# A change to a kernel

A Trainium2 kernel in raw Bass. Each change is traced through the code before it is run; then its result is given, and at the end why.

## The inputs

From the reference program:

~~~python
kernel_name = 'mk_gnn_preln_d1_gnn_r8_38d407'
_drawn_inputs = setup_inputs
def setup_inputs(seed: int=0):
    np.random.seed(seed)
    _w = jnp.asarray
    def _rec_inputs():
        import jax
        import jax.numpy as jnp
        _gk = jax.random.key(seed)
        x = -0.0001006 + 1 * jax.random.normal(jax.random.fold_in(_gk, 1), (6250, 96), jnp.float32)
        _s = jax.random.randint(jax.random.fold_in(_gk, 2), (50000,), 0, 6250, jnp.int32)
        _d = jax.random.randint(jax.random.fold_in(_gk, 3), (50000,), 0, 6250, jnp.int32)
        _loop = jnp.arange(6250, dtype=jnp.int32)
        src = jnp.concatenate([_s, _d, _loop])
        dst = jnp.concatenate([_d, _s, _loop])
        _o = jnp.argsort(dst, stable=True)
        src = src[_o]
        dst = dst[_o]
        edge_attr_96 = 5.93493e-05 + 1.00006 * jax.random.normal(jax.random.fold_in(_gk, 11), (106250, 96), jnp.float32)
        return (x, src, dst, edge_attr_96)
    x, src, dst, edge_attr_96 = _rec_inputs()
    def _L0_gnn_setup():
        import jax, jax.numpy as jnp
        import numpy as np
        N_NODES = 6250
        N_EDGES = 100000
        NIN = 96
        NOUT = 96
        key = jax.random.key(seed)
        ks = jax.random.split(key, 10)
        s = 1.0 / np.sqrt(NIN)
        so = 1.0 / np.sqrt(NOUT)
        return {'x': jax.random.normal(ks[0], (N_NODES, NIN), dtype=jnp.float32), 'edge_index': jax.random.randint(ks[1], (2, N_EDGES), 0, N_NODES, dtype=jnp.int64), 'edge_attr': jax.random.normal(ks[2], (N_EDGES, NIN), dtype=jnp.float32), 'W_edge': jax.random.uniform(ks[3], (NIN, NIN), jnp.float32, -s, s), 'b_edge': jax.random.uniform(ks[4], (NIN,), jnp.float32, -s, s), 'eps': jnp.zeros((), dtype=jnp.float32), 'W1': jax.random.uniform(ks[5], (NOUT, NIN), jnp.float32, -s, s), 'b1': jax.random.uniform(ks[6], (NOUT,), jnp.float32, -s, s), 'W2': jax.random.uniform(ks[7], (NOUT, NOUT), jnp.float32, -so, so), 'b2': jax.random.uniform(ks[8], (NOUT,), jnp.float32, -so, so)}
    _L0_gnn_all = _L0_gnn_setup()
    _L0_gnn_in = {k: v for k, v in _L0_gnn_all.items() if k in ('W_edge', 'b_edge', 'eps', 'W1', 'b1', 'W2', 'b2')}
    del _L0_gnn_all
    return {'x': x, 'src': src, 'dst': dst, 'edge_attr_96': edge_attr_96, 'L0_gnn_W_edge': _L0_gnn_in['W_edge'], 'L0_gnn_b_edge': _L0_gnn_in['b_edge'], 'L0_gnn_eps': _L0_gnn_in['eps'], 'L0_gnn_W1': _L0_gnn_in['W1'], 'L0_gnn_b1': _L0_gnn_in['b1'], 'L0_gnn_W2': _L0_gnn_in['W2'], 'L0_gnn_b2': _L0_gnn_in['b2']}
def setup_inputs(seed=0):
    import zlib
    import numpy as np
    out = dict(_drawn_inputs(seed))
    spreads = {}
    factors = {'L0_gnn_b1': 6.168}
    for name, (base, spread) in spreads.items():
        noise = np.random.default_rng([zlib.crc32(name.encode()), seed]).standard_normal(out[name].shape)
        drawn = base * np.exp(spread * noise) if base else spread * noise
        out[name] = jnp.asarray(drawn.astype(out[name].dtype))
    for name, factor in factors.items():
        out[name] = (out[name] * factor).astype(out[name].dtype)
    return out
~~~

## The kernel

This version passes the check below. Lines that stand in the diff are not repeated here, as marked.

~~~python
from contextlib import ExitStack
import numpy as np
import concourse.bass as bass
from concourse import mybir
ALU = mybir.AluOpType
# ... lines 6 to 11 stand in the diff
HALF_TILES = 5
WINDOW = 128
# ... lines 14 to 50 stand in the diff
                       if i < len(halves[k])) for i in range(len(halves[g]))] for g in range(GROUPS)]
# ... lines 52 to 60 stand in the diff
        def sb(name, shape, dt=F32):
            return ctx.enter_context(nc.sbuf_tensor(name, shape, dt))
        def psum(name, shape, dt=F32):
            return ctx.enter_context(nc.psum_tensor(name, shape, dt))
        def sem(name):
            return ctx.enter_context(nc.semaphore(name))
        x_all = sb("x_all", [NP, COLS * D])
        h_all = sb("h_all", [NP, COLS * D])
        stats = sb("stats", [NP, COLS, 6])
        raw_stats = sb("raw_stats", [128, GROUP_TILES, 6])
        mean2 = sb("mean2", [128, COLS + GROUP_TILES])
        gap = sb("gap", [128, COLS + GROUP_TILES])
        spread2 = sb("spread2", [128, COLS + GROUP_TILES])
        std = sb("std", [128, COLS + GROUP_TILES])
        rstd = sb("rstd", [128, COLS + GROUP_TILES])
# ... lines 76 to 82 stand in the diff
        w1 = sb("w1", [D, D])
        b1_col = sb("b1_col", [D, 1])
        w2 = sb("w2", [D + 1, WINDOW])
        ident = sb("ident", [128, 128])
        iota_sb = sb("iota_sb", [128, WINDOW])
        dst_by_row = sb("dst_by_row", [BOUND_ROWS, dst_rows.shape[1]], I32)
        first_last = sb("first_last", [BOUND_ROWS, 2])
        bounds_f = sb("bounds_f", [128, 2 * BOUND_ROWS])
        bounds_i = sb("bounds_i", [1, 2 * BOUND_ROWS], I32)
        src_all = sb("src_all", [128, TILES + 1], I32)
        dst_all = sb("dst_all", [128, TILES + 1], I32)
# ... lines 94 to 111 stand in the diff
        dst_in = sem("dst_in")
        dst_rows_in = sem("dst_rows_in")
        weights_in = sem("weights_in")
        ident_made = sem("ident_made")
        iota_made = sem("iota_made")
        iota_copied = sem("iota_copied")
        ones_set = sem("ones_set")
        hidden_ones_set = sem("hidden_ones_set")
        dve_step = sem("dve_step")
        var_ready = sem("var_ready")
        std_done = sem("std_done")
        norm_ready = sem("norm_ready")
        h_done = sem("h_done")
        table_stored = sem("table_stored")
        raw_var_ready = sem("raw_var_ready")
        raw_std_done = sem("raw_std_done")
        raw_norm_ready = sem("raw_norm_ready")
        raw_h_done = sem("raw_h_done")
        bounds_min_max = sem("bounds_min_max")
        bounds_spread = sem("bounds_spread")
        bounds_ready = sem("bounds_ready")
        one_eps_set = sem("one_eps_set")
        h_turned = sem("h_turned")
        h_turned_copied = sem("h_turned_copied")
# ... lines 136 to 141 stand in the diff
        tail_gather_in = sem("tail_gather_in")
        tail_edge_done = sem("tail_edge_done")
        tail_added = sem("tail_added")
        tail_relu_done = sem("tail_relu_done")
        edge_done = sem("edge_done")
        added = sem("added")
        relu_done = sem("relu_done")
        select_made = sem("select_made")
        agg_done = sem("agg_done")
        agg_copied = sem("agg_copied")
        fold_done = sem("fold_done")
        acc_summed = sem("acc_summed")
        offsets_made = sem("offsets_made")
        acc_final = sem("acc_final")
        mlp_relu_done = sem("mlp_relu_done")
        mlp2_done = sem("mlp2_done")
        result_done = sem("result_done")
        stored = sem("stored")
        x_dram = x.rearrange("(p j) d -> p (j d)", p=NP)
# ... lines 161 to 175 stand in the diff
        def _(sp):
            sp.dma_start(src_all[:, 0:first_tiles], src_tiles[:, 0:first_tiles]).then_inc(src_first_in, 16)
            for c in range(LN_CHUNKS):
# ... lines 179 to 200 stand in the diff
                    sp.dma_start(out_dram[a:b, c, :], x_blocks[a:b, c, :]).then_inc(stored, 16)
            sp.wait_ge(stored, 16 * BLOCKS * len(spread))
        @block.gpsimd
        def _(pool):
            nc.gpsimd.memset(ident[:], 0.0).then_inc(ident_made, 1)
            pool.wait_ge(ident_made, 1)
# ... lines 207 to 212 stand in the diff
                tile = first_tile[g] + t
                nc.gpsimd.indirect_dma_start(
                    out=gathered[slot][:, t * D:(t + 1) * D], out_offset=None, in_=table,
                    in_offset=bass.IndirectOffsetOnAxis(ap=src_all[:, tile:tile + 1], axis=0),
                ).then_inc(gather_in[slot][half], 16)
            pool.wait_ge(src_first_in, 16)
            for g in range(RAW_GROUPS):
                for t in range(GROUP_TILES):
                    gather(x, g, t)
            pool.wait_ge(src_rest_in, 16)
            pool.wait_ge(table_stored, 16 * len(spread) * LN_CHUNKS)
            nc.gpsimd.indirect_dma_start(
                out=tail_gathered[:], out_offset=None, in_=h_table,
                in_offset=bass.IndirectOffsetOnAxis(ap=src_all[0:TAIL, TILES:TILES + 1], axis=0),
            ).then_inc(tail_gather_in, 16)
            for g in range(RAW_GROUPS, GROUPS):
                if g >= GATHER_RING:
                    pool.wait_ge(added, adds_to[g - GATHER_RING + 1])
                for t in range(sizes[g]):
                    gather(h_table, g, t)
        @block.scalar
        def _(act):
            act.dma_start(w_edge[0:D, :], w_edge_t).then_inc(weights_in, 16)
            act.dma_start(w_edge[D:D + 1, :], b_edge.rearrange("(a d) -> a d", a=1)).then_inc(weights_in, 16)
            act.dma_start(scale_eps[:], eps.rearrange("(a b) -> a b", a=1).broadcast_to((D, 1))).then_inc(weights_in, 16)
            act.dma_start(w1[:], w1_t).then_inc(weights_in, 16)
            act.dma_start(b1_col[:], b1.rearrange("(d a) -> d a", a=1)).then_inc(weights_in, 16)
            act.dma_start(w2[0:D, 0:D], w2_t).then_inc(weights_in, 16)
            act.dma_start(w2[D:D + 1, 0:D], b2.rearrange("(a d) -> a d", a=1)).then_inc(weights_in, 16)
# ... lines 242 to 248 stand in the diff
                nc.scalar.activation(std[0:NP, cols], spread2[0:NP, cols], ACT.Sqrt, bias=eps_col[0:NP, :],
                                     scale=1.0 / D).then_inc(std_done, 1)
                act.wait_ge(norm_ready, c + 1)
                for col in range(c * LN_COLS, (c + 1) * LN_COLS):
                    at = slice(col * D, (col + 1) * D)
                    last = nc.scalar.activation(h_all[:, at], x_all[:, at], ACT.Relu,
                                                bias=shift[0:NP, col:col + 1], scale=rstd[0:NP, col:col + 1])
                last.then_inc(h_done, 1)
# ... lines 257 to 265 stand in the diff
            base = COLS
            for g in range(GROUPS):
                if g < RAW_GROUPS:
                    act.wait_ge(raw_var_ready, g + 1)
                    nc.scalar.activation(std[:, base:base + GROUP_TILES], spread2[:, base:base + GROUP_TILES], ACT.Sqrt,
                                         bias=eps_col[:], scale=1.0 / D).then_inc(raw_std_done, 1)
                    act.wait_ge(raw_norm_ready, g + 1)
                    for t in range(GROUP_TILES):
                        tile = gathered[g][:, t * D:(t + 1) * D]
                        last = nc.scalar.activation(tile, tile, ACT.Relu, bias=shift[:, base + t:base + t + 1],
                                                    scale=rstd[:, base + t:base + t + 1])
# ... lines 277 to 283 stand in the diff
                    nc.scalar.activation(msg_tail[:], msg_tail[:], ACT.Relu).then_inc(tail_relu_done, 1)
                if BASE_FROM <= g < BASE_FROM + BASES:
                    if g == BASE_FROM:
                        act.wait_ge(one_eps_set, 1)
                    turned_copy(g - BASE_FROM)
            act.wait_ge(acc_final, 1)
            act.wait_ge(hidden_ones_set, 1)
            for c in range(BLOCKS):
                cols = slice(c * BLOCK, (c + 1) * BLOCK)
                nc.scalar.activation(hidden[0:D, cols], acc[:, cols], ACT.Relu,
                                     bias=b1_col[:, 0:1]).then_inc(mlp_relu_done, 1)
        @block.tensor
        def _(pe):
            def edge_features(g):
                pe.wait_ge(edges_in[g % EDGE_RING], 16 * (g // EDGE_RING + 1))
                for t in range(sizes[g]):
                    at = (t % HALF_TILES) * D
                    mm = pe.matmul(edge_ps[g % 2][t // HALF_TILES][:, at:at + D],
# ... lines 302 to 307 stand in the diff
            edge_features(1)
            pe.wait_ge(tail_in, 16)
            pe.wait_ge(iota_copied, 1)
            pe.matmul(tail_ps[0:TAIL, :], edge_tail_in[:], w_edge[:], start=True, stop=True).then_inc(tail_edge_done, 1)
# ... lines 312 to 318 stand in the diff
            pe.wait_ge(bounds_ready, 2)
            window = pe.alloc_register("pe_window")
            pe.reg_mov(window, 1)
            def sum_windows(g, tiles, first, last):
                with pe.Fori(first, last + 1, WINDOW):
# ... lines 324 to 366 stand in the diff
                    pe.wait_ge(result_done, c - 3)
                for i in range(RUN):
                    mm = pe.matmul(edge_ps[c % 2][c // 2 % 2][0:NP, i * D:i * D + WINDOW], hidden_nodes[:, c, i, :],
                                   w2[:], start=True, stop=True)
                mm.then_inc(mlp2_done, 1)
        @block.vector
        def _(dve):
            steps = [0]
            def ordered(instruction):
                steps[0] += 1
                instruction.then_inc(dve_step, 1)
                dve.wait_ge(dve_step, steps[0])
            nc.vector.memset(eps_col[:], LN_EPS)
            nc.vector.memset(w2[:, D:WINDOW], 0.0)
            for b in range(EDGE_RING):
                nc.vector.memset(edge_in[b][D:D + 1, :], 1.0)
            nc.vector.memset(edge_tail_in[D:D + 1, :], 1.0).then_inc(ones_set, 1)
            def combine(of, at, count, parts):
                cols = slice(at, at + count)
                nc.vector.tensor_tensor(gap[0:parts, cols], of[:, :, 1], of[:, :, 4], ALU.subtract)
                nc.vector.tensor_tensor(spread2[0:parts, cols], of[:, :, 2], of[:, :, 5], ALU.add)
                ordered(nc.vector.tensor_tensor(mean2[0:parts, cols], of[:, :, 1], of[:, :, 4], ALU.add))
                ordered(nc.vector.tensor_tensor(gap[0:parts, cols], gap[0:parts, cols], gap[0:parts, cols], ALU.mult))
                return nc.vector.scalar_tensor_tensor(spread2[0:parts, cols], gap[0:parts, cols], D / 4.0,
                                                      spread2[0:parts, cols], ALU.mult, ALU.add)
            def scale_and_shift(at, count, parts):
                cols = slice(at, at + count)
                ordered(nc.vector.reciprocal(rstd[0:parts, cols], std[0:parts, cols]))
                return nc.vector.scalar_tensor_tensor(shift[0:parts, cols], mean2[0:parts, cols], -0.5,
                                                      rstd[0:parts, cols], ALU.mult, ALU.mult)
            for c in range(LN_CHUNKS):
                dve.wait_ge(x_in[c], 16 * len(spread))
                for col in range(c * LN_COLS, (c + 1) * LN_COLS):
                    last = nc.vector.bn_stats(stats[:, col, :], x_all[:, col * D:(col + 1) * D])
                ordered(last)
                combine(stats[:, c * LN_COLS:(c + 1) * LN_COLS, :], c * LN_COLS, LN_COLS, NP).then_inc(var_ready, 1)
                if c >= 1:
                    dve.wait_ge(std_done, c)
                    scale_and_shift((c - 1) * LN_COLS, LN_COLS, NP).then_inc(norm_ready, 1)
            dve.wait_ge(std_done, LN_CHUNKS)
            scale_and_shift((LN_CHUNKS - 1) * LN_COLS, LN_COLS, NP).then_inc(norm_ready, 1)
            nc.vector.memset(acc[:], 0.0).then_inc(acc_summed, 1)
            dve.wait_ge(dst_rows_in, 16)
            nc.vector.tensor_reduce(first_last[:, 0:1], dst_by_row[:], AX.X, ALU.min).then_inc(bounds_min_max, 1)
            nc.vector.tensor_reduce(first_last[:, 1:2], dst_by_row[:], AX.X, ALU.max).then_inc(bounds_min_max, 1)
# ... lines 412 to 459 stand in the diff
                first = dve.value_load(bounds_i[0:1, g:g + 1], min_val=0, max_val=N - 1)
                last_dst = dve.value_load(bounds_i[0:1, BOUND_ROWS + g:BOUND_ROWS + g + 1], min_val=0, max_val=N - 1)
                if g < RAW_GROUPS:
                    if g >= 1:
                        dve.wait_ge(raw_h_done, g)
                    for t in range(GROUP_TILES):
                        dve.wait_ge(gather_in[slot][t // HALF_TILES], 16 * gathers_to[g][t // HALF_TILES])
                        last = nc.vector.bn_stats(raw_stats[:, t, :], gathered[slot][:, t * D:(t + 1) * D])
                    ordered(last)
                    combine(raw_stats[:], base_col, GROUP_TILES, 128).then_inc(raw_var_ready, 1)
# ... lines 470 to 475 stand in the diff
                    nc.vector.tensor_tensor(msg[g % 2][:, t0 * D:t1 * D], edge_ps[g % 2][i][:, 0:(t1 - t0) * D],
                                            gathered[slot][:, t0 * D:t1 * D], ALU.add).then_inc(added, 1)
                if g == RAW_GROUPS:
                    dve.wait_ge(tail_edge_done, 1)
# ... lines 480 to 489 stand in the diff
            nc.vector.memset(eps_col[:], 0.0).then_inc(acc_final, 1)
            dve.wait_ge(x_again_in, 16 * len(spread))
            for c in range(BLOCKS):
                dve.wait_ge(mlp2_done, c + 1)
                nc.vector.tensor_tensor(x_blocks[:, c, :], x_blocks[:, c, :], edge_ps[c % 2][c // 2 % 2][0:NP, 0:RUN * D],
                                        ALU.add).then_inc(result_done, 1)
def kernel(x, src, dst, edge_attr_96, L0_gnn_W_edge, L0_gnn_b_edge, L0_gnn_eps, L0_gnn_W1, L0_gnn_b1, L0_gnn_W2,
           L0_gnn_b2):
    import concourse.bacc as bacc
# ... lines 499 to 517 stand in the diff
        "b_edge": np.asarray(L0_gnn_b_edge),
        "eps": np.asarray(L0_gnn_eps).reshape(1),
        "w1_t": np.asarray(L0_gnn_W1).T,
        "b1": np.asarray(L0_gnn_b1),
        "w2_t": np.asarray(L0_gnn_W2).T,
        "b2": np.asarray(L0_gnn_b2),
    }
    nc = bacc.Bacc("TRN2", target_bir_lowering=False, num_devices=1)
    arrays, args = {}, {}
    for name, a in laid_out.items():
        a = np.ascontiguousarray(a)
        arrays[f"{name}_dram"] = a
        args[name] = nc.dram_tensor(f"{name}_dram", a.shape, mybir.dt.from_np(a.dtype), kind="ExternalInput").ap()
    out = nc.dram_tensor("out_dram", x.shape, F32, kind="ExternalOutput").ap()
    gnn_layer(nc, out=out, **args)
    result = run_bass_kernel_spmd(nc, [arrays], core_ids=[0])
    return result.results[0]["out_dram"]
~~~

## The check

Each version is built for the chip and then run in the instruction-level simulator with its race detector on. The run must end, and the outputs must be finite and agree with the reference within bounds. A version can fail by a data race, a semaphore race, a deadlock, NaN or inf, wrong values, a read of memory that it has not written, or a refusal by the build. The simulator fills memory that was never written with NaN and refuses most reads of bytes that still belong to an earlier tile.

## Change 1, to the kernel above

~~~diff
--- before.py
+++ after.py
@@ -6,6 +6,7 @@
 ACT = mybir.ActivationFunctionType
 F32 = mybir.dt.float32
 I32 = mybir.dt.int32
+BF16 = mybir.dt.bfloat16
 AX = mybir.AxisListType
 EDGE_TILE = 128
 GROUP_TILES = 10
@@ -14,37 +15,47 @@
 BANK = 512
 LN_EPS = 1e-5
 RAW_GROUPS = 3
-LAST_TILES = 5
+LAST_TILES = 6
+PE_FROM = 7
+PE_AHEAD = 3
+SRC_CHUNK = 17
+SPLITS = 3
 GATHER_RING = 5
 EDGE_RING = 3
 NODE_PARTS = 125
 NODE_RUN = 5
 LN_COLS = 10
-BASE_COLS = 4
+BASE_COLS = 3
 BASE_FROM = 2
-BOUND_ROWS = 96
+BOUND_ROWS = 80
 def engine_spread(parts):
     whole = parts - parts % 16
     return [(0, whole)] + ([(whole, parts)] if whole < parts else [])
 def group_sizes(tiles):
-    ends = 2 * LAST_TILES
-    whole = (tiles - ends) // GROUP_TILES
-    return [GROUP_TILES] * whole + [LAST_TILES] * ((tiles - whole * GROUP_TILES) // LAST_TILES)
-def gnn_layer(nc, x, edge_t, src_tiles, dst_tiles, dst_rows, w_edge_t, b_edge,
+    rest = tiles - 2 * LAST_TILES - PE_FROM * GROUP_TILES
+    paired = rest // (GROUP_TILES + 1)
+    assert paired * (GROUP_TILES + 1) == rest
+    return [(GROUP_TILES, 0)] * PE_FROM + [(GROUP_TILES, 1)] * paired + [(LAST_TILES, 0)] * 2
+def gnn_layer(nc, x, edge_t, src_tiles, pe_src, dst_tiles, dst_rows, w_edge_t, b_edge,
               eps, w1_t, b1, w2_t, b2, out):
     N, D = x.shape
     E = edge_t.shape[1]
     TILES, TAIL = E // EDGE_TILE, E % EDGE_TILE
-    sizes = group_sizes(TILES)
+    pairs = group_sizes(TILES)
+    sizes = [by_pool for by_pool, _ in pairs]
+    tiles_of = [by_pool + by_pe for by_pool, by_pe in pairs]
+    pe_index = [sum(by_pe for _, by_pe in pairs[:g]) if pairs[g][1] else None for g in range(len(pairs))]
+    PE_TILES = sum(by_pe for _, by_pe in pairs)
     GROUPS = len(sizes)
     LAST = GROUPS - 1
-    GE = GROUP_TILES * EDGE_TILE
+    MOST = max(tiles_of)
+    GE = MOST * EDGE_TILE
     NP, RUN = NODE_PARTS, NODE_RUN
     BLOCK = NP * RUN
     BLOCKS = N // BLOCK
     COLS = N // NP
     HALF = HALF_TILES * D
-    first_tile = [sum(sizes[:g]) for g in range(GROUPS)]
+    first_tile = [sum(tiles_of[:g]) for g in range(GROUPS)]
     halves = [[(t, min(t + HALF_TILES, n)) for t in range(0, n, HALF_TILES)] for n in sizes]
     adds_to = [sum(len(h) for h in halves[:g]) for g in range(GROUPS + 1)]
     gathers_to = [[sum(halves[k][i][1] - halves[k][i][0] for k in range(g % GATHER_RING, g + 1, GATHER_RING)
@@ -52,9 +63,12 @@
     base_steps = [(j, min(j + BASE_COLS, COLS)) for j in range(0, COLS, BASE_COLS)]
     BASES = len(base_steps)
     LN_CHUNKS = COLS // LN_COLS
-    assert sum(sizes) == TILES and N == BLOCKS * BLOCK and COLS % LN_COLS == 0 and GROUPS <= BOUND_ROWS
+    SRC_CHUNKS = PE_TILES // SRC_CHUNK
+    HS = SPLITS * D
+    SRCS = SRC_CHUNK * EDGE_TILE
+    assert sum(tiles_of) == TILES and PE_TILES % SRC_CHUNK == 0 and PE_FROM >= LN_CHUNKS + 2 and N == BLOCKS * BLOCK and COLS % LN_COLS == 0 and GROUPS <= BOUND_ROWS
     assert 0 < TAIL and HALF <= BANK and D + WINDOW // 4 == WINDOW and (RUN - 1) * D + WINDOW <= BANK
-    assert BASE_FROM + BASES < GROUPS and BASE_COLS * NP <= BANK
+    assert BASE_FROM + BASES < GROUPS and BASE_COLS * NP + WINDOW <= BANK and 2 * SRCS <= COLS * D
     spread = engine_spread(NP)
     h_table = nc.dram_tensor("h_table", (N, D), F32, kind="Internal").ap()
     with ExitStack() as ctx:
@@ -76,7 +90,11 @@
         shift = sb("shift", [128, COLS + GROUP_TILES])
         eps_col = sb("eps_col", [128, 1])
         acc = sb("acc", [D, N + WINDOW])
-        h_turned_sb = [sb(f"h_turned_sb{b}", [D, BASE_COLS * NP]) for b in range(2)]
+        h_turned_sb = sb("h_turned_sb", [D, BASE_COLS * NP])
+        hs_or_hidden = sb("hs_or_hidden", [128, COLS * HS // 2])
+        left_over = sb("left_over", [NP, LN_COLS * D])
+        onehot = [sb(f"onehot{b}", [NP, COLS, EDGE_TILE], BF16) for b in range(2)]
+        first_node = sb("first_node", [128, 1])
         scale_eps = sb("scale_eps", [D, 1])
         scale_one_eps = sb("scale_one_eps", [D, 1])
         w_edge = sb("w_edge", [D + 1, D])
@@ -94,18 +112,16 @@
         dst_rel = sb("dst_rel", [128, TILES + 1])
         edge_in = [sb(f"edge_in{b}", [D + 1, GE]) for b in range(EDGE_RING)]
         gathered = [sb(f"gathered{b}", [128, GROUP_TILES * D]) for b in range(GATHER_RING)]
-        msg = [sb(f"msg{b}", [128, GROUP_TILES * D]) for b in range(2)]
-        select = sb("select", [128, GROUP_TILES + 1, WINDOW])
+        msg = [sb(f"msg{b}", [128, MOST * D]) for b in range(2)]
+        select = sb("select", [128, MOST, WINDOW])
         agg_sb = sb("agg_sb", [D, WINDOW])
         edge_tail_in = sb("edge_tail_in", [D + 1, TAIL])
         tail_gathered = sb("tail_gathered", [TAIL, D])
         msg_tail = sb("msg_tail", [TAIL, D])
-        hidden = sb("hidden", [D + 1, N])
         edge_ps = [[psum(f"edge_ps{b}{i}", [128, BANK]) for i in range(2)] for b in range(2)]
-        agg_ps = psum("agg_ps", [128, BANK])
-        z_ps = psum("z_ps", [128, BANK])
-        iota_ps = psum("iota_ps", [128, BANK])
-        work_ps = psum("work_ps", [128, BANK])
+        pe_ps = [psum(f"pe_ps{b}", [128, BANK]) for b in range(2)]
+        sums_ps = psum("sums_ps", [128, BANK])
+        base_ps = psum("base_ps", [128, BANK])
         src_first_in = sem("src_first_in")
         src_rest_in = sem("src_rest_in")
         x_in = [sem(f"x_in{c}") for c in range(LN_CHUNKS)]
@@ -136,6 +152,12 @@
         base_made = sem("base_made")
         base_added = sem("base_added")
         x_again_in = sem("x_again_in")
+        split_step = sem("split_step")
+        hs_made = sem("hs_made")
+        pe_src_in = sem("pe_src_in")
+        node_made = sem("node_made")
+        onehot_made = sem("onehot_made")
+        pe_gathered = sem("pe_gathered")
         edges_in = [sem(f"edges_in{b}") for b in range(EDGE_RING)]
         gather_in = [[sem(f"gather_in{b}{i}") for i in range(2)] for b in range(GATHER_RING)]
         tail_in = sem("tail_in")
@@ -161,15 +183,23 @@
         table_dram = h_table.rearrange("(p j) d -> p (j d)", p=NP)
         x_by_block = x.rearrange("(w p i) d -> p w (i d)", p=NP, i=RUN)
         out_dram = out.rearrange("(w p i) d -> p w (i d)", p=NP, i=RUN)
-        x_blocks = x_all[:].rearrange("p (w c) -> p w c", w=BLOCKS)
+        agg_ps = sums_ps[:, 0:WINDOW]
+        z_ps = sums_ps[:, WINDOW:2 * WINDOW]
+        tail_ps = sums_ps[:, 2 * WINDOW:2 * WINDOW + D]
+        bounds_ps = base_ps[:, 0:2 * BOUND_ROWS]
+        iota_ps = base_ps[:, BANK - WINDOW:BANK]
+        x_blocks = h_all[:].rearrange("p (w c) -> p w c", w=BLOCKS)
+        src_row = x_all[:, 0:SRCS].bitcast(I32)
+        node_of = x_all[:, SRCS:2 * SRCS].bitcast(BF16)
+        hs = hs_or_hidden[0:NP, :].bitcast(BF16).rearrange("p (j c) -> p j c", c=HS)
+        hidden = hs_or_hidden[0:D + 1, 0:N]
         acc_nodes = acc[:, 0:N].rearrange("f (p j) -> f j p", p=NP)
-        hidden_nodes = hidden[:].rearrange("f (w p i) -> f w i p", p=NP, i=RUN)
-        tail_ps = iota_ps[:, WINDOW:WINDOW + D]
+        hidden_nodes = hidden.rearrange("f (w p i) -> f w i p", p=NP, i=RUN)
         first_tiles = RAW_GROUPS * GROUP_TILES
         def chunk_of(c):
             return slice(c * LN_COLS * D, (c + 1) * LN_COLS * D)
         def edges_of(g):
-            return edge_t[:, first_tile[g] * EDGE_TILE:(first_tile[g] + sizes[g]) * EDGE_TILE]
+            return edge_t[:, first_tile[g] * EDGE_TILE:(first_tile[g] + tiles_of[g]) * EDGE_TILE]
         N_WEIGHTS = 7
         block = ctx.enter_context(nc.Block())
         @block.sync
@@ -179,22 +209,32 @@
                 for a, b in spread:
                     sp.dma_start(x_all[a:b, chunk_of(c)], x_dram[a:b, chunk_of(c)]).then_inc(x_in[c], 16)
             sp.dma_start(dst_all[:], dst_tiles).then_inc(dst_in, 16)
-            sp.dma_start(edge_in[0][0:D, :], edges_of(0)).then_inc(edges_in[0], 16)
+            sp.dma_start(edge_in[0][0:D, 0:GROUP_TILES * EDGE_TILE], edges_of(0)).then_inc(edges_in[0], 16)
             sp.dma_start(src_all[:, first_tiles:TILES + 1], src_tiles[:, first_tiles:TILES + 1]).then_inc(src_rest_in, 16)
             for g in range(1, EDGE_RING):
-                sp.dma_start(edge_in[g][0:D, :], edges_of(g)).then_inc(edges_in[g], 16)
+                sp.dma_start(edge_in[g][0:D, 0:GROUP_TILES * EDGE_TILE], edges_of(g)).then_inc(edges_in[g], 16)
             for c in range(LN_CHUNKS):
                 sp.wait_ge(h_done, c + 1)
                 for a, b in spread:
                     sp.dma_start(table_dram[a:b, chunk_of(c)], h_all[a:b, chunk_of(c)]).then_inc(table_stored, 16)
+            def load_pe_src(c):
+                for a, b in spread:
+                    sp.dma_start(src_row[a:b, :], pe_src[c:c + 1, :].broadcast_to((b - a, SRCS))).then_inc(pe_src_in, 16)
+            load_pe_src(0)
             for g in range(EDGE_RING, GROUPS):
                 sp.wait_ge(edge_done, g - EDGE_RING + 1)
-                n = sizes[g] * EDGE_TILE
+                if pe_index[g - EDGE_RING] is not None:
+                    sp.wait_ge(pe_gathered, pe_index[g - EDGE_RING] + 1)
+                n = tiles_of[g] * EDGE_TILE
                 sp.dma_start(edge_in[g % EDGE_RING][0:D, 0:n], edges_of(g)).then_inc(edges_in[g % EDGE_RING], 16)
-                if g == BASE_FROM + BASES:
-                    sp.wait_ge(table_stored, 16 * len(spread) * LN_CHUNKS)
+                if g == BASE_FROM + BASES + EDGE_RING:
+                    sp.wait_ge(h_turned, BASES)
+                    sp.wait_ge(hs_made, LN_CHUNKS)
                     for a, b in spread:
                         sp.dma_start(x_blocks[a:b, :, :], x_by_block[a:b, :, :]).then_inc(x_again_in, 16)
+                if pe_index[g] is not None and pe_index[g] % SRC_CHUNK == 0 and pe_index[g] + SRC_CHUNK < PE_TILES:
+                    sp.wait_ge(node_made, pe_index[g] // SRC_CHUNK + 1)
+                    load_pe_src(pe_index[g] // SRC_CHUNK + 1)
             for c in range(BLOCKS):
                 sp.wait_ge(result_done, c + 1)
                 for a, b in spread:
@@ -207,6 +247,8 @@
             nc.gpsimd.affine_select(out=ident[:], in_=ident[:], compare_op=ALU.not_equal, fill=1.0, base=0,
                                     pattern=[[-1, 128]], channel_multiplier=1).then_inc(ident_made, 1)
             nc.gpsimd.iota(iota_sb[:], [[1, WINDOW]], base=0, channel_multiplier=0,
+                           allow_small_or_imprecise_dtypes=True).then_inc(iota_made, 1)
+            nc.gpsimd.iota(first_node[:], [[0, 1]], base=0, channel_multiplier=COLS,
                            allow_small_or_imprecise_dtypes=True).then_inc(iota_made, 1)
             def gather(table, g, t):
                 slot, half = g % GATHER_RING, t // HALF_TILES
@@ -242,7 +284,7 @@
             act.dma_start(dst_by_row[:], dst_rows).then_inc(dst_rows_in, 16)
             act.dma_start(edge_tail_in[0:D, :], edge_t[:, TILES * EDGE_TILE:E]).then_inc(tail_in, 16)
             act.wait_ge(iota_made, 1)
-            nc.scalar.copy(iota_ps[:, 0:WINDOW], iota_sb[:]).then_inc(iota_copied, 1)
+            nc.scalar.copy(iota_ps, iota_sb[:]).then_inc(iota_copied, 1)
             def norm_chunk(c):
                 cols = slice(c * LN_COLS, (c + 1) * LN_COLS)
                 act.wait_ge(var_ready, c + 1)
@@ -257,9 +299,7 @@
             def turned_copy(k):
                 n = (base_steps[k][1] - base_steps[k][0]) * NP
                 act.wait_ge(h_turned, k + 1)
-                if k >= 2:
-                    act.wait_ge(base_made, k - 1)
-                nc.scalar.activation(h_turned_sb[k % 2][:, 0:n], work_ps[0:D, 0:n], ACT.Copy,
+                nc.scalar.activation(h_turned_sb[:, 0:n], base_ps[0:D, 0:n], ACT.Copy,
                                      scale=scale_one_eps[:, 0:1]).then_inc(h_turned_copied, 1)
             for c in range(LN_CHUNKS):
                 norm_chunk(c)
@@ -277,7 +317,8 @@
                     last.then_inc(raw_h_done, 1)
                 for i in range(len(halves[g])):
                     act.wait_ge(added, adds_to[g] + i + 1)
-                    half = msg[g % 2][:, i * HALF:(i + 1) * HALF]
+                    ends = halves[g][i][1] if i + 1 < len(halves[g]) else tiles_of[g]
+                    half = msg[g % 2][:, halves[g][i][0] * D:ends * D]
                     nc.scalar.activation(half, half, ACT.Relu).then_inc(relu_done, 1)
                 if g == RAW_GROUPS:
                     act.wait_ge(tail_added, 1)
@@ -302,6 +343,14 @@
                                    edge_in[g % EDGE_RING][:, t * EDGE_TILE:(t + 1) * EDGE_TILE], w_edge[:],
                                    start=True, stop=True)
                 mm.then_inc(edge_done, 1)
+            def gather_by_matmul(g):
+                k = pe_index[g]
+                pe.wait_ge(onehot_made, k + 1)
+                for j in range(COLS):
+                    pe.matmul(pe_ps[g % 2][:, 0:HS], onehot[k % 2][:, j, :], hs[:, j, :],
+                              start=(j == 0), stop=(j == COLS - 1))
+                pe.matmul(pe_ps[g % 2][:, 0:D], edge_in[g % EDGE_RING][:, sizes[g] * EDGE_TILE:tiles_of[g] * EDGE_TILE],
+                          w_edge[:], start=False, stop=True).then_inc(pe_gathered, 1)
             pe.wait_ge(weights_in, 16 * N_WEIGHTS)
             pe.wait_ge(ones_set, 1)
             edge_features(0)
@@ -312,7 +361,7 @@
             pe.wait_ge(ident_made, 2)
             pe.wait_ge(bounds_min_max, 2)
             for k in range(2):
-                mm = pe.matmul(z_ps[:, k * BOUND_ROWS:(k + 1) * BOUND_ROWS],
+                mm = pe.matmul(bounds_ps[:, k * BOUND_ROWS:(k + 1) * BOUND_ROWS],
                                first_last[:, k:k + 1].broadcast_to((BOUND_ROWS, 128)),
                                ident[0:BOUND_ROWS, 0:BOUND_ROWS], start=True, stop=True)
             mm.then_inc(bounds_spread, 1)
@@ -324,43 +373,44 @@
                     this_window = pe.snap(window)
                     pe.wait_ge(select_made, this_window)
                     for t in range(tiles):
-                        data, rows = (msg[g % 2][:, t * D:(t + 1) * D], 128) if t < sizes[g] else (msg_tail[:], TAIL)
-                        mm = pe.matmul(agg_ps[0:D, 0:WINDOW], data, select[0:rows, t, :],
+                        data, rows = (msg[g % 2][:, t * D:(t + 1) * D], 128) if t < tiles_of[g] else (msg_tail[:], TAIL)
+                        mm = pe.matmul(agg_ps[0:D, :], data, select[0:rows, t, :],
                                        start=(t == 0), stop=(t == tiles - 1))
                     mm.then_inc(agg_done, 1)
                     pe.wait_ge(agg_copied, this_window)
                     pe.wait_ge(acc_summed, this_window)
-                    pe.matmul(z_ps[0:D, 0:WINDOW], w1[:], agg_sb[:], start=True, stop=True).then_inc(fold_done, 1)
+                    pe.matmul(z_ps[0:D, :], w1[:], agg_sb[:], start=True, stop=True).then_inc(fold_done, 1)
                     pe.reg_add(window, window, 1)
             def turn_base(k):
                 j0, j1 = base_steps[k]
                 pe.wait_ge(h_done, (j1 - 1) // LN_COLS + 1)
                 if k >= 1:
-                    pe.wait_ge(h_turned_copied, k)
+                    pe.wait_ge(base_added, k)
                 for j in range(j0, j1):
-                    mm = pe.transpose(work_ps[0:D, (j - j0) * NP:(j - j0 + 1) * NP], h_all[:, j * D:(j + 1) * D],
+                    mm = pe.transpose(base_ps[0:D, (j - j0) * NP:(j - j0 + 1) * NP], h_all[:, j * D:(j + 1) * D],
                                       ident[0:NP, 0:NP])
                 mm.then_inc(h_turned, 1)
             def make_base(k):
                 n = (base_steps[k][1] - base_steps[k][0]) * NP
                 pe.wait_ge(h_turned_copied, k + 1)
-                pe.wait_ge(acc_summed, pe.snap(window))
-                pe.matmul(z_ps[0:D, 0:n], w1[:], h_turned_sb[k % 2][:, 0:n], start=True, stop=True).then_inc(base_made, 1)
+                pe.matmul(base_ps[0:D, 0:n], w1[:], h_turned_sb[:, 0:n], start=True, stop=True).then_inc(base_made, 1)
             for g in range(GROUPS):
                 first = pe.value_load(bounds_i[0:1, g:g + 1], min_val=0, max_val=N - 1)
                 last = pe.value_load(bounds_i[0:1, BOUND_ROWS + g:BOUND_ROWS + g + 1], min_val=0, max_val=N - 1)
                 pe.wait_ge(relu_done, adds_to[g + 1])
                 if g == LAST:
                     pe.wait_ge(tail_relu_done, 1)
-                if BASE_FROM < g <= BASE_FROM + BASES:
-                    pe.wait_ge(base_added, g - BASE_FROM)
-                sum_windows(g, sizes[g] + (g == LAST), first, last)
+                sum_windows(g, tiles_of[g] + (g == LAST), first, last)
                 if BASE_FROM <= g < BASE_FROM + BASES:
                     turn_base(g - BASE_FROM)
                 if g + 2 < GROUPS:
                     edge_features(g + 2)
                 if BASE_FROM <= g < BASE_FROM + BASES:
                     make_base(g - BASE_FROM)
+                if g + 2 < GROUPS and pe_index[g + 2] is not None:
+                    if pe_index[g + 2] == 0:
+                        pe.wait_ge(hs_made, LN_CHUNKS)
+                    gather_by_matmul(g + 2)
             for c in range(BLOCKS):
                 pe.wait_ge(mlp_relu_done, c + 1)
                 if c >= 4:
@@ -412,48 +462,86 @@
             dve.wait_ge(weights_in, 16 * N_WEIGHTS)
             nc.vector.tensor_scalar(scale_one_eps[:], scale_eps[:], 1.0, None, ALU.add).then_inc(one_eps_set, 1)
             dve.wait_ge(bounds_spread, 1)
-            nc.vector.tensor_copy(bounds_f[:], z_ps[:, 0:2 * BOUND_ROWS]).then_inc(bounds_ready, 1)
-            nc.vector.tensor_copy(bounds_i[:], z_ps[0:1, 0:2 * BOUND_ROWS]).then_inc(bounds_ready, 1)
+            nc.vector.tensor_copy(bounds_f[:], bounds_ps).then_inc(bounds_ready, 1)
+            nc.vector.tensor_copy(bounds_i[:], bounds_ps[0:1, :]).then_inc(bounds_ready, 1)
             dve.wait_ge(bounds_ready, 2)
             dve.wait_ge(dst_in, 16)
-            whole = sizes.count(GROUP_TILES)
-            nc.vector.tensor_tensor(
-                dst_rel[:, 0:whole * GROUP_TILES].rearrange("p (g t) -> p g t", t=GROUP_TILES),
-                dst_all[:, 0:whole * GROUP_TILES].rearrange("p (g t) -> p g t", t=GROUP_TILES),
-                bounds_f[:, 0:whole].unsqueeze(2).broadcast_to((128, whole, GROUP_TILES)), ALU.subtract)
-            for g in range(whole, GROUPS):
-                cols = slice(first_tile[g], first_tile[g] + sizes[g] + (g == LAST))
-                made = nc.vector.tensor_scalar(dst_rel[:, cols], dst_all[:, cols], bounds_f[:, g:g + 1], None, ALU.subtract)
-            made.then_inc(offsets_made, 1)
+            runs = [(0, PE_FROM), (PE_FROM, GROUPS - 2), (GROUPS - 2, GROUPS - 1)]
+            for g0, g1 in runs:
+                n = tiles_of[g0]
+                cols = slice(first_tile[g0], first_tile[g0] + (g1 - g0) * n)
+                nc.vector.tensor_tensor(
+                    dst_rel[:, cols].rearrange("p (g t) -> p g t", t=n),
+                    dst_all[:, cols].rearrange("p (g t) -> p g t", t=n),
+                    bounds_f[:, g0:g1].unsqueeze(2).broadcast_to((128, g1 - g0, n)), ALU.subtract)
+            cols = slice(first_tile[LAST], TILES + 1)
+            nc.vector.tensor_scalar(dst_rel[:, cols], dst_all[:, cols], bounds_f[:, LAST:LAST + 1], None,
+                                    ALU.subtract).then_inc(offsets_made, 1)
             dve.wait_ge(iota_copied, 1)
+            def make_select(at, tiles):
+                nc.vector.tensor_tensor(
+                    select[:, 0:tiles, :],
+                    iota_ps.unsqueeze(1).broadcast_to((128, tiles, WINDOW)),
+                    dst_rel[:, bass.ds(at, tiles)].unsqueeze(2).broadcast_to((128, tiles, WINDOW)),
+                    ALU.is_equal).then_inc(select_made, 1)
+            dve.wait_ge(offsets_made, 1)
+            make_select(0, tiles_of[0])
             window = dve.alloc_register("dve_window")
             dve.reg_mov(window, 1)
-            def sum_windows(g, tiles, first, last):
+            over = dve.alloc_register("dve_over")
+            def sum_windows(g, first, last):
                 at = first_tile[g]
+                tiles = tiles_of[g] + (g == LAST)
+                step = 0 if g == LAST else tiles
+                widest = tiles if g == LAST else max(tiles, tiles_of[g + 1] + (g + 1 == LAST))
                 with dve.Fori(first, last + 1, WINDOW) as base:
                     this_window = dve.snap(window)
-                    dve.wait_ge(offsets_made, this_window)
-                    nc.vector.tensor_tensor(
-                        select[:, 0:tiles, :],
-                        iota_ps[:, 0:WINDOW].unsqueeze(1).broadcast_to((128, tiles, WINDOW)),
-                        dst_rel[:, at:at + tiles].unsqueeze(2).broadcast_to((128, tiles, WINDOW)),
-                        ALU.is_equal).then_inc(select_made, 1)
                     dve.wait_ge(agg_done, this_window)
-                    nc.vector.tensor_copy(agg_sb[:], agg_ps[0:D, 0:WINDOW]).then_inc(agg_copied, 1)
+                    nc.vector.tensor_copy(agg_sb[:], agg_ps[0:D, :]).then_inc(agg_copied, 1)
                     nc.vector.tensor_scalar(dst_rel[:, at:at + tiles], dst_rel[:, at:at + tiles], float(-WINDOW), None,
                                             ALU.add).then_inc(offsets_made, 1)
+                    dve.reg_mov(over, last - base - WINDOW)
+                    dve.reg_alu(over, over, 31, ALU.logical_shift_right)
+                    dve.reg_mul(over, over, step)
+                    dve.wait_ge(offsets_made, this_window + 1)
+                    dve.reg_add(over, over, at)
+                    make_select(dve.snap(over, min_val=at, max_val=at + step), widest)
                     dve.wait_ge(fold_done, this_window)
                     dve.wait_ge(acc_summed, this_window)
                     nc.vector.tensor_tensor(acc[:, bass.ds(base, WINDOW)], acc[:, bass.ds(base, WINDOW)],
-                                            z_ps[0:D, 0:WINDOW], ALU.add).then_inc(acc_summed, 1)
+                                            z_ps[0:D, :], ALU.add).then_inc(acc_summed, 1)
                     dve.reg_add(window, window, 1)
             def add_base(k):
                 j0, j1 = base_steps[k]
                 dve.wait_ge(base_made, k + 1)
                 dve.wait_ge(acc_summed, dve.snap(window))
                 nc.vector.tensor_tensor(acc_nodes[:, j0:j1, :], acc_nodes[:, j0:j1, :],
-                                        z_ps[0:D, 0:(j1 - j0) * NP].rearrange("f (j p) -> f j p", p=NP),
+                                        base_ps[0:D, 0:(j1 - j0) * NP].rearrange("f (j p) -> f j p", p=NP),
                                         ALU.add).then_inc(base_added, 1)
+            def split_table(c):
+                h = h_all[:, chunk_of(c)].rearrange("p (j d) -> p j d", d=D)
+                left = left_over[:].rearrange("p (j d) -> p j d", d=D)
+                cols = slice(c * LN_COLS, (c + 1) * LN_COLS)
+                dve.wait_ge(h_done, c + 1)
+                ordered(nc.vector.tensor_copy(hs[:, cols, 0:D], h))
+                ordered(nc.vector.tensor_tensor(left, h, hs[:, cols, 0:D], ALU.subtract))
+                ordered(nc.vector.tensor_copy(hs[:, cols, D:2 * D], left))
+                ordered(nc.vector.tensor_tensor(left, left, hs[:, cols, D:2 * D], ALU.subtract))
+                nc.vector.tensor_copy(hs[:, cols, 2 * D:HS], left).then_inc(hs_made, 1)
+            def find_nodes(c):
+                dve.wait_ge(pe_src_in, 16 * len(spread) * (c + 1))
+                at = (c % 2) * SRCS
+                nc.vector.tensor_scalar(node_of[:, at:at + SRCS], src_row, first_node[0:NP, 0:1], -1.0,
+                                        ALU.subtract, ALU.max).then_inc(node_made, 1)
+                dve.wait_ge(node_made, c + 1)
+            def make_onehot(k):
+                at = (k // SRC_CHUNK % 2) * SRCS + k % SRC_CHUNK * EDGE_TILE
+                if k >= 2:
+                    dve.wait_ge(pe_gathered, k - 1)
+                for j in range(COLS):
+                    last = nc.vector.tensor_scalar(onehot[k % 2][:, j, :], node_of[:, at:at + EDGE_TILE], float(j), None,
+                                                   ALU.is_equal)
+                last.then_inc(onehot_made, 1)
             base_col = COLS
             for g in range(GROUPS):
                 slot = g % GATHER_RING
@@ -470,6 +558,10 @@
                     dve.wait_ge(raw_std_done, g + 1)
                     scale_and_shift(base_col, GROUP_TILES, 128).then_inc(raw_norm_ready, 1)
                     dve.wait_ge(raw_h_done, g + 1)
+                if pe_index[g] is not None:
+                    dve.wait_ge(pe_gathered, pe_index[g] + 1)
+                    nc.vector.tensor_reduce(msg[g % 2][:, sizes[g] * D:tiles_of[g] * D],
+                                            pe_ps[g % 2][:, 0:HS].rearrange("p (s d) -> p d s", s=SPLITS), AX.X, ALU.add)
                 dve.wait_ge(edge_done, g + 1)
                 for i, (t0, t1) in enumerate(halves[g]):
                     dve.wait_ge(gather_in[slot][i], 16 * gathers_to[g][i])
@@ -480,10 +572,19 @@
                     dve.wait_ge(tail_gather_in, 16)
                     nc.vector.tensor_tensor(msg_tail[:], tail_ps[0:TAIL, :], tail_gathered[:],
                                             ALU.add).then_inc(tail_added, 1)
+                if g + PE_AHEAD < GROUPS and pe_index[g + PE_AHEAD] is not None:
+                    k = pe_index[g + PE_AHEAD]
+                    if k % SRC_CHUNK == 0:
+                        find_nodes(k // SRC_CHUNK)
+                    make_onehot(k)
+                if g == LAST - 1:
+                    dve.wait_ge(pe_gathered, PE_TILES)
                     nc.vector.memset(hidden[D:D + 1, :], 1.0).then_inc(hidden_ones_set, 1)
                 if BASE_FROM < g <= BASE_FROM + BASES:
                     dve.wait_ge(base_added, g - BASE_FROM)
-                sum_windows(g, sizes[g] + (g == LAST), first, last_dst)
+                sum_windows(g, first, last_dst)
+                if g < LN_CHUNKS:
+                    split_table(g)
                 if BASE_FROM <= g < BASE_FROM + BASES:
                     add_base(g - BASE_FROM)
             dve.wait_ge(acc_summed, dve.snap(window))
@@ -499,19 +600,21 @@
     from concourse.bass_utils import run_bass_kernel_spmd
     x, src, dst, edge = (np.asarray(a) for a in (x, src, dst, edge_attr_96))
     E, D = edge.shape
-    sizes = group_sizes(E // EDGE_TILE)
+    pairs = group_sizes(E // EDGE_TILE)
+    ends = np.cumsum([by_pool + by_pe for by_pool, by_pe in pairs])
+    pe_tiles = [end - 1 for end, (_, by_pe) in zip(ends, pairs) if by_pe]
     def by_tile(index):
         tiles = -(-E // EDGE_TILE)
         return np.pad(index, (0, tiles * EDGE_TILE - E)).reshape(tiles, EDGE_TILE).T
     def by_group(index):
-        ends = np.cumsum(sizes) * EDGE_TILE
-        ends[-1] = E
-        rows = [np.resize(part, GROUP_TILES * EDGE_TILE) for part in np.split(index, ends[:-1])]
+        bounds = ends * EDGE_TILE
+        rows = [np.resize(part, (GROUP_TILES + 1) * EDGE_TILE) for part in np.split(index, bounds[:-1])]
         return np.stack(rows + rows[-1:] * (BOUND_ROWS - len(rows)))
     laid_out = {
         "x": x,
         "edge_t": edge.T,
         "src_tiles": by_tile(src),
+        "pe_src": by_tile(src).T[pe_tiles].reshape(-1, SRC_CHUNK * EDGE_TILE),
         "dst_tiles": by_tile(dst),
         "dst_rows": by_group(dst),
         "w_edge_t": np.asarray(L0_gnn_W_edge).T,
~~~

### Trace

1. The diff, hunk by hunk.
- Constants: `LAST_TILES` 6, `PE_FROM` 7, `PE_AHEAD` 3, `SRC_CHUNK` 17, `BASE_COLS` 3, `BOUND_ROWS` 80; groups become (pool, PE) tile pairs.
- SBUF: one `h_turned_sb`; new `hs_or_hidden`, `left_over`, `onehot[2]`, `first_node`; wider `edge_in`, `msg`; `select` has `MOST` rows; `hidden` removed.
- PSUM: `pe_ps[2]`, `sums_ps`, `base_ps` replace four banks; six new semaphores.
- Views: `agg_ps`, `z_ps`, `tail_ps` in `sums_ps`; `bounds_ps`, `iota_ps` in `base_ps`; `x_blocks` on `h_all`; `src_row`, `node_of` on `x_all`.
- SP: `load_pe_src`, new waits, reload of x into `h_all`.
- Pool: iota into `first_node`.
- ACT: `turned_copy` loses its `base_made` wait; the last ReLU half covers the PE tile.
- PE: `gather_by_matmul`; `turn_base` waits `base_added`; `make_base` loses its `acc_summed` wait.
- DVE: `make_select` runs one window ahead; `split_table`, `find_nodes`, `make_onehot`, a reduce from `pe_ps`; the `hidden` memset moves.
- Host: `pe_src`, wider `dst_rows`.

2. Counts. E = 106250 gives TILES 830, TAIL 10. rest = 830 − 12 − 70 = 748 = 68 × 11. GROUPS = 7 + 68 + 2 = 77 ≤ 80, LAST 76. PE_TILES 68 = 4 × 17, with `pe_index[g]` = g − 7 for g = 7..74. COLS 50, BASES 17, LN_CHUNKS 5. 3 × 125 + 128 = 503 ≤ 512, and 2 × 2176 = 4352 ≤ 4800. The asserts hold.

3. Space, bytes per partition. `x_all` and `h_all` 38400; `acc` 25512; `hs_or_hidden` 28800; `onehot` 25600; `edge_in` 3 × 5632 = 16896; `gathered` 19200; `msg` 8448; `select` 5632; `src_all`, `dst_all`, `dst_rel` 9972; `dst_by_row` 5632; `left_over` 3840; `h_turned_sb` 1500. That makes 189432. The rest: stats 1440, six 240-byte rows 1440, weights 1280, `ident` and `iota_sb` 1024, bounds 1288, `agg_sb` 512, tail buffers 808, columns 20, together 7812. The total is 197244, about 193 KiB, under the roughly 208 KiB that the Trainium skill page "SBUF — State Buffer" gives as usable. PSUM uses 4 + 2 + 1 + 1 = 8 banks.

4. Does `base_ps` see two engines at once? It now holds `iota_ps` in columns 384..511, and the bounds or the turned base in columns 0..374. The Trainium skill page "PSUM — Partial Sum Buffer" states that two engines on one bank and quadrant collide, at disjoint columns too, and reads against reads too.
- First use: ACT's `nc.scalar.copy(iota_ps, ...)` increments `iota_copied`. PE passes `pe.wait_ge(iota_copied, 1)` before the bounds matmuls. DVE reads after `bounds_spread`. That chain is closed.
- Group 2, k = 0: PE ends `sum_windows(2, ...)` with the fold matmul, behind `agg_copied` and `acc_summed` of that window. `turn_base(0)` follows with only `h_done`, and its transposes write `base_ps[0:D, 0:375]`.
- In that same window DVE copies `agg_sb`, updates `dst_rel`, then runs `make_select(...)`, which reads `iota_ps` on 128 partitions and increments `select_made` to window + 1. PE waits for that value only at the top of the next window, in group 3, after `turn_base(0)` and `make_base(0)`.
- Both chains start from the same `agg_copied` increment. The transposes (partitions 0..95) and the select (10 × 128 columns) therefore have no order between them and run close together.
- ACT's `turned_copy(0)` reads `base_ps` behind `h_turned` only, also unordered with that select.
- For k ≥ 1, `pe.wait_ge(base_added, k)` is met by `add_base(k − 1)` of the group before, which precedes this group's selects on DVE. It closes nothing here.
This is a bank conflict, repeated in groups 2 to 18.

5. Does `sums_ps` hold? PE's tail matmul writes `tail_ps` early, and DVE reads it in group 3 behind `tail_edge_done`.
- Window w: the aggregation writes `agg_ps` behind `select_made ≥ w`. That select is now issued in window w − 1, before DVE's `acc` add that reads `z_ps` behind `fold_done`.
- Inside one group, or across groups, PE's write of `agg_ps` for window w is tied to the read of `z_ps` for w − 1 only through `relu_done`. At a group's first window that wait follows DVE's `added` increments, issued after the `acc` add. At a second window of a group no such wait stands: `acc_summed ≥ w` comes after the aggregation matmuls.
- A group of 1408 edges spans about 83 nodes at 17 edges a node, so one window is the rule with these inputs. This second conflict is unlikely to be met.

6. Is `first_node` ordered before its reader? Pool's iota increments `iota_made` to 2. The printed waits are `act.wait_ge(iota_made, 1)` only, and `find_nodes` waits `pe_src_in`. DVE earlier passes `gather_in` waits on DMAs that Pool issued after the iota, which proves issue, not completion. Also, `iota_made ≥ 1` now has two unordered increments behind it, the first from the `iota_sb` iota. Both are suspect. The read comes at group 4, later than step 4; the wait is met by the first increment in ordinary runs.

7. The aliases on `x_all`. `load_pe_src(0)` follows `h_done ≥ 5`, so ACT's reads of `x_all` have ended, and DVE's `bn_stats` precede them through `var_ready`. `load_pe_src(c + 1)` waits `node_made ≥ c + 1`, which also keeps the `pe_src_in` counts 32, 64, 96, 128 apart. `node_of` occupies words 2176..4351, clear of `src_row`. For c = 1, SP issues at g = 7 and DVE needs it at g = 21; no cycle forms.

8. `onehot` and `pe_ps`. `make_onehot(k)` runs at g = k + 4 behind `pe_gathered ≥ k − 1`, given by PE at g = k + 3; PE uses it at g = k + 5. The write of `pe_ps[(g + 2) % 2]` follows `relu_done` of group g, which comes after DVE's reduce of that bank. The closing matmul with `start=False` adds onto columns 0..95, whose bits are set. Values of `node_of` from 0 to 49 are exact in bf16, and larger ones cannot round down to 49.

9. Reload and `hidden`. The write to `h_all` at g = 22 waits `h_turned ≥ 17` and `hs_made ≥ 5`. The `table_stored` wait is gone, but Pool waits on it before the gathers that `edge_done ≥ 20` depends on through `relu_done`. The `hidden` memset at g = 75 waits `pe_gathered ≥ 68`, after the last read of `hs`.

10. The early select. `over` is 1 when last − base − 128 is negative, so the start moves to the next group. For g = 74, 814 − 11 + 11 = 814 plus 11 columns stays within 831; for g = 75, 824 + 7 = 831 fits. The first tiles here are 70 + 67 × 11 = 807, then 818 and 824, so the g = 74 case is 818 + 11 = 829, which also fits. Whether the builder accepts `last - base - WINDOW` in `reg_mov` is not shown by the printed lines.

11. Weighing. The unordered sharing of `base_ps` among PE's transposes, ACT's copy and DVE's select is missing a wait on every schedule and is met first at group 2. The `first_node` read and the two-increment `iota_made` wait rank below it, and no printed line forces a refusal or a cycle. The forecast is a data race, as a PSUM bank conflict.

Verdict before the run: it fails with a data race (chance of passing: 22 in 100).

### Result

The version failed with a data race.

~~~text
PsumBankConflict: PSUM bank conflict (core 0): PE WRITE(base_ps) and the earlier DVE READ(base_ps) both use PSUM bank 7, partitions 0-31, and nothing orders them: the earlier instruction is DVE instruction #180 and engine PE is only synchronized with DVE instructions through #178.
Prior Instruction I-11725 : DVE TensorTensor out=[dt.float32@select_set:[[1408, 128], [1, 1280]]] in=[dt.float32@base_ps_set+384:[[512, 128], [0, 10], [1, 128]], dt.float32@dst_rel_set:R[DVE_tmp_11728][[831, 128], [1, 10], [0, 128]]] op=AluOpType.is_equal  update:S[select_made]++1
Current Instruction I-3384 :  PE Matmult wait:S[h_done]>=1 out=[dt.float32@base_ps_set:[[512, 96], [1, 125]]] in=[dt.float32@ident_set:[[128, 125], [1, 125]], dt.float32@h_all_set:[[4800, 125], [1, 96]]] start_tensor_calc=True stop_tensor_calc=True is_transpose=True tile_size=(128, 128) tile_position=(0, 0) 
~~~

## Trying a fix

Step 4 found it: PE's transpose I-3384 writes `base_ps`, bank 7, unordered with DVE select I-11725 (#180) at offset 384; PE is synchronized only through #178. PE must await that select. `sums_ps` has the same slip: step 5's second window, and group 3's `tail_ps` read. `first_node` is step 6's.

~~~diff
--- before.py
+++ after.py
@@ -284,5 +284,5 @@
             act.dma_start(dst_by_row[:], dst_rows).then_inc(dst_rows_in, 16)
             act.dma_start(edge_tail_in[0:D, :], edge_t[:, TILES * EDGE_TILE:E]).then_inc(tail_in, 16)
-            act.wait_ge(iota_made, 1)
+            act.wait_ge(iota_made, 2)
             nc.scalar.copy(iota_ps, iota_sb[:]).then_inc(iota_copied, 1)
             def norm_chunk(c):
@@ -373,4 +373,5 @@
                     this_window = pe.snap(window)
                     pe.wait_ge(select_made, this_window)
+                    pe.wait_ge(acc_summed, this_window)
                     for t in range(tiles):
                         data, rows = (msg[g % 2][:, t * D:(t + 1) * D], 128) if t < tiles_of[g] else (msg_tail[:], TAIL)
@@ -379,5 +380,4 @@
                     mm.then_inc(agg_done, 1)
                     pe.wait_ge(agg_copied, this_window)
-                    pe.wait_ge(acc_summed, this_window)
                     pe.matmul(z_ps[0:D, :], w1[:], agg_sb[:], start=True, stop=True).then_inc(fold_done, 1)
                     pe.reg_add(window, window, 1)
@@ -385,4 +385,5 @@
                 j0, j1 = base_steps[k]
                 pe.wait_ge(h_done, (j1 - 1) // LN_COLS + 1)
+                pe.wait_ge(select_made, pe.snap(window))
                 if k >= 1:
                     pe.wait_ge(base_added, k)
@@ -399,5 +400,5 @@
                 last = pe.value_load(bounds_i[0:1, BOUND_ROWS + g:BOUND_ROWS + g + 1], min_val=0, max_val=N - 1)
                 pe.wait_ge(relu_done, adds_to[g + 1])
-                if g == LAST:
+                if g == RAW_GROUPS:
                     pe.wait_ge(tail_relu_done, 1)
                 sum_windows(g, tiles_of[g] + (g == LAST), first, last)
~~~

After `sum_windows`, PE's `window` equals the count that the early select reaches, and DVE issues no further select before `add_base`. The earlier `acc_summed` wait and the `tail_relu_done` wait at group 3 order both `sums_ps` reads before aggregation; `iota_made` 2 reaches DVE through `iota_copied`. Each awaited increment needs no later PE work, so no cycle appears. Space is unchanged. The remaining risk is a hidden fault in the one-hot path, which runs later. Chance of passing: 85 in 100.

The patched version stopped with an error in the simulator.

~~~text
RuntimeError: I-3654: start=False matmul into pe_ps1 outside an open accumulation group in that PSUM bank (none started, already stopped, or the data belongs to another group): missing start=True?
~~~

### A second try, on top of the first

The first bank conflict is gone, and a second fault that it hid now shows. The message refuses I-3654, a `start=False` matmul into `pe_ps1` with no open accumulation group. `pe_index[7]` is 0, so the first call is `gather_by_matmul(7)`, into `pe_ps[7 % 2]`. Its loop opens the group at j = 0 and closes it at j = 49 through `stop=(j == COLS - 1)`; the edge matmul then comes with `start=False`. Step 8 looked at the set bits only. A repair can put the edge matmul inside the group. Placing the edge matmul after j = 0 lets a full-width matmul both open and close the group. The other printed accumulation, in `sum_windows`, is closed by its own last tile.

~~~diff
--- before.py
+++ after.py
@@ -348,8 +348,11 @@
                 pe.wait_ge(onehot_made, k + 1)
                 for j in range(COLS):
-                    pe.matmul(pe_ps[g % 2][:, 0:HS], onehot[k % 2][:, j, :], hs[:, j, :],
-                              start=(j == 0), stop=(j == COLS - 1))
-                pe.matmul(pe_ps[g % 2][:, 0:D], edge_in[g % EDGE_RING][:, sizes[g] * EDGE_TILE:tiles_of[g] * EDGE_TILE],
-                          w_edge[:], start=False, stop=True).then_inc(pe_gathered, 1)
+                    mm = pe.matmul(pe_ps[g % 2][:, 0:HS], onehot[k % 2][:, j, :], hs[:, j, :],
+                                   start=(j == 0), stop=(j == COLS - 1))
+                    if j == 0:
+                        pe.matmul(pe_ps[g % 2][:, 0:D],
+                                  edge_in[g % EDGE_RING][:, sizes[g] * EDGE_TILE:tiles_of[g] * EDGE_TILE],
+                                  w_edge[:], start=False, stop=False)
+                mm.then_inc(pe_gathered, 1)
             pe.wait_ge(weights_in, 16 * N_WEIGHTS)
             pe.wait_ge(ones_set, 1)
~~~

The matmul at j = 0 sets the bits of all 288 columns, the edge matmul adds to columns 0..95, and j = 49 closes the whole width. `pe_gathered` rises once per call, after the last read of `edge_in`, `onehot` and `hs`, so every count holds. The sum has the same terms in another order. The risks are a rule against a narrower matmul inside a group, and later faults in the reload or the result path. Chance of passing: 83 in 100.

The patched version passed the check.

The last run confirms both repairs in the simulator, and the patched version was not run on a chip. The `select_made` wait cures the bank conflict, at the price of the overlap of `turn_base` with DVE's select. No run tested the `acc_summed`, `tail_relu_done` or `iota_made` hunks alone. For the `tail_ps` read `tail_added` would do; `tail_relu_done` also makes PE wait for ACT's ReLU.

## Why change 1 failed

The Trainium skill page "PSUM — Partial Sum Buffer" gives the rule for the first fault: two engines must be ordered per bank and quadrant, even at disjoint columns. The original kernel kept `iota_ps` and the transposes' `work_ps` in separate banks, so no wait was needed between them. On a chip, that page says an overlap in time raises `PSUM_COLLISION` and mostly gives the reader wrong data (not run).

The second fault is one of form. In this kernel the simulator accepts a `start=False` matmul only while an accumulation group is open in its bank, and a matmul with `stop=True` closes the group. By the same page a set stop flag has no observable effect on hardware and the bits stay set. There the edge matmul would have added onto columns 0..95 as step 8 says. The patch keeps that sum and makes its group well formed.

The trace in hindsight. Step 4 named the reported pair. Step 8 looked at the bits of the closing matmul and missed that its group was already stopped, which the second run refused.

Step 10's "814 − 11 + 11 = 814" gives a false start for g = 74; the start is 807 + 11 = 818, as that step then corrects.

Step 5 missed one hazard: DVE's `tail_ps` read in group 3 is unordered with PE's `agg_ps` writes in `sums_ps`, since the select for that group's first window is now issued in group 2. No run reported it. The patched version orders it, and closes step 5's second-window conflict with the earlier `acc_summed` wait.

Step 6's `first_node` read is closed by `act.wait_ge(iota_made, 2)`, which DVE inherits through `iota_copied`. Its words "two unordered increments" are false: both iotas stand on Pool's one queue, and every core does its share of the first before its share of the second, so the second increment comes after the first. The wait for 1 therefore did cover `iota_sb`, and only `first_node` needed the 2. The first failing run passed `act.wait_ge(iota_made, 1)` and both iotas without a report before it stopped in group 2. That run also settles step 10's doubt: the `reg_mov` expression builds.

To carry over. When PSUM tensors are merged into column ranges of one bank, list every engine access to that bank and find what orders each cross-engine pair that shares a quadrant. Include reads of constant data such as `iota_ps`, above all when such a read is moved ahead of the wait that covers it. For a sum made by several matmuls, check also that the `stop=True` stands on the last of them.
